# A change to a kernel

A Trainium2 kernel in raw Bass for eight cores. Each change is traced through the code before it is run; then its result is given, and at the end why.

## The inputs

The reference program's inputs, by name, type and shape, before any split over the cores:

~~~text
L0_attn_hidden_states: float32 [4, 4096, 1024]
L0_attn_Wqkv_kernel: float32 [1024, 3072]
L0_attn_Wqkv_bias: float32 [3072]
L0_attn_Wo_kernel: float32 [1024, 1024]
L0_attn_Wo_bias: float32 [1024]
L0_attn_rope_cache: float32 [256, 32, 2]
L0_ffn_W_r: float32 [1024, 1024]
L0_ffn_W_k: float32 [1024, 1024]
L0_ffn_W_v: float32 [1024, 1024]
L0_ffn_mu_r: float32 [1024]
L0_ffn_mu_k: float32 [1024]
~~~

## The kernel

This version passes the check below. Parts that the changes do not touch are left out, as marked.

~~~python
import numpy as np
import ml_dtypes
import concourse.bass as bass
import concourse.mybir as mybir
from concourse.bass_utils import run_bass_kernel_spmd
from contextlib import ExitStack
F32 = mybir.dt.float32
F16 = mybir.dt.float16
BF16 = mybir.dt.bfloat16
AF = mybir.ActivationFunctionType
ALU = mybir.AluOpType
AX = mybir.AxisListType
AP = bass.AP
NH, HD, DM = 16, 64, 1024
NT = 18
FIRST, LAST = 2, 17
GROUPS = {1: [[0, 1], [2, 3, 4, 5], [6, 7, 8, 9], [10, 11, 12, 13], [14, 15, 16, 17]],
# ... lines 18 to 20 left out
PAIRS = {st: [(g, tl[2 * i:2 * i + 2], 256 * i) for g, tl in enumerate(GROUPS[st]) for i in range(len(tl) // 2)]
         for st in GROUPS}
PAIRS_TO = {st: [sum(1 for p in PAIRS[st] if p[0] <= g) for g in range(len(GROUPS[st]))] for st in GROUPS}
XPAR = {1: 0, 3: 1}
def units_of_ffn():
    order, kind_no = {}, {}
    for st in GROUPS:
        n, kn = 0, {"k": 0, "r": 0, "v": 0}
        for b in BLOCKS[st]:
            kind, g = b[0], int(b[1:])
            subs = range(8) if kind == "k" else [(i, js) for i in range(len(GROUPS[st][g])) for js in range(2)]
            for s in subs:
                order[st, kind, g, s] = n
                kind_no[st, kind, g, s] = kn[kind]
                n += 1
                kn[kind] += 1
        for kind in "krv":
            kind_no[st, kind, "all"] = kn[kind]
    return order, kind_no
UN, UK = units_of_ffn()
# ... lines 41 to 48 stand in the diff
    n = LN[key]
    if n < PE_TRANSPOSED:
# ... lines 51 to 72 stand in the diff
    if t < NT:
        u += [("k", 0), ("k", 1)]
        if t >= 1:
            u += [("q", 0), ("q", 1)]
        u += [("v", 0), ("v", 1)]
    if t == 4:
        u += [("b", 0), ("b", 1)]
    if 1 <= t - 4 <= LAST:
# ... lines 81 to 84 left out
U2, EA, EO = {}, {}, {}
U2_LIST = []
for _t in range(STEPS):
    for _u in units_of_step(_t):
        if _u is not None:
            key = (_t,) + _u
            U2[key] = len(U2_LIST)
            U2_LIST.append(key)
            if _u[0] in "bo":
                EO[key] = len(EO) + 1
            else:
                EA[key] = len(EA) + 1
def kv_slot(t):
# ... lines 98 to 106 stand in the diff
    x0_d = dt("x0", [NT * 128, DM], F32, kind="ExternalInput").ap()
    wqkv_d = dt("wqkv", [DM, 3 * DM], F32, kind="ExternalInput").ap()
    wqkvb_d = dt("wqkvb", [1, 3 * DM], F32, kind="ExternalInput").ap()
    bvt_d = dt("bvt", [128, 8], F32, kind="ExternalInput").ap()
    wo_d = dt("wo", [DM, DM], F32, kind="ExternalInput").ap()
    wob_d = dt("wob", [1, DM], F32, kind="ExternalInput").ap()
    wr_d = dt("wr", [DM, DM], F32, kind="ExternalInput").ap()
    wk_d = dt("wk", [DM, DM], F32, kind="ExternalInput").ap()
    wv_d = dt("wv", [DM, DM], F32, kind="ExternalInput").ap()
    mu_d = dt("mu", [128, 16], F32, kind="ExternalInput").ap()
    cs_d = dt("cs", [128, 2, 3, 64], F32, kind="ExternalInput").ap()
    ident_d = dt("identx", [128, 128], F16, kind="ExternalInput").ap()
# ... lines 119 to 130 stand in the diff
    gates_sb = sb("gates_sb", [128, 3, 256], BF16)
    mu_sb = sb("mu_sb", [128, 16], F32)
    negmu = sb("negmu", [128, 16], F32)
# ... lines 134 to 139 stand in the diff
    nall = sb("nall", [128, 128, 2], F32)
    kq = sb("kq", [128, NT + 1, 2], F32)
    cb = sb("cb", [128, NT], F32)
    cbt = sb("cbt", [128, 2], F32)
    nrm = sb("nrm", [128, NH], F32)
    zs = sb("zs", [128, 2, 4], F32)
    rt = sb("rt", [128, 2, 3, 64], F16)
    ffn, att = {}, {}
# ... lines 148 to 154 stand in the diff
                 ("bqk", [128, 2 * DM], F16), ("hfm", [128, 8, 128], F16), ("padA", [128, 1280], F16),
                 ("kT", [128, 6, 8, 128], F16), ("vaug", [128, 6, NH * 65], F16),
                 ("qT", [128, 4, 16, 128], F16), ("probs", [128, 4, 768], BF16),
                 ("attn_tm", [128, 2, DM], F16), ("attnfm", [128, 2, 8, 128], F16),
                 ("bo_in", [1, DM], F16), ("bvt_sb", [128, 8], F16), ("bo16", [128, DM], F16)]
    with ExitStack() as s1:
        for n, s, d in FFN_TILES:
            ffn[n] = s1.enter_context(nc.sbuf_tensor(n, s, d))
    with ExitStack() as s2:
        for n, s, d in ATT_TILES:
            att[n] = s2.enter_context(nc.sbuf_tensor(n, s, d))
    pj = st.enter_context(nc.psum_tensor("pj", [128, 2, 512], F32))
    pv = st.enter_context(nc.psum_tensor("pv", [128, 2, 512], F32))
    sc = st.enter_context(nc.psum_tensor("sc", [128, 2, 1024], F32))
    def bank(st_, n):
        b = (n + (2 if st_ == 3 else 0)) % 8
        if b < 2:
            return pj[:, b, :]
        if b < 4:
            return pv[:, b - 2, :]
# ... lines 175 to 187 stand in the diff
    lnf, d_fm, th, t_sb = ffn["lnf"], ffn["d_fm"], ffn["th"], ffn["t_sb"]
    def gpsimd_program(g):
        own = [0]
# ... lines 191 to 198 stand in the diff
            s = n % 4
            g.wait_ge(S["stt"], n + 1)
# ... lines 201 to 256 stand in the diff
            step(g.tensor_scalar(cbt[:, 0:1], kq[:, a, 0:1], kq[:, b, 0:1], kq[:, c, 0:1], ALU.max, ALU.max))
            g.wait_ge(S["pl"], own[0])
            step(g.tensor_tensor(cbt[:, 1:2], cbt[:, 0:1], kq[:, i + 1, 1:2], ALU.mult))
            g.wait_ge(S["pl"], own[0])
# ... lines 261 to 284 stand in the diff
            if t == 19:
                for u in (4, 5):
# ... lines 287 to 320 stand in the diff
        for sn in ("wq", "wka", "wo", "w3k", "w3r"):
            g.wait_ge(S[sn], 128)
    def sync_program(y):
        def load(ph, t):
            src = x0_d if ph == 1 else xscr
            y.dma_start(xtile(ph, t), src[t * 128:(t + 1) * 128, :]).then_inc(S[ld_sem(ph, t)], 16)
        def ffn_transpose(stg, t):
            p = next(i for i, pr in enumerate(PAIRS[stg]) if t in pr[1])
            o = 16 + 128 * PAIRS[stg][p][1].index(t)
            y.wait_ge(S["ap"], LN[stg, t] + 1)
# ... lines 331 to 333 left out
            y.dma_start(lnf[:, p % 2, :, o:o + 128], ln_tm[:, LN[stg, t] % 2, :], transpose=True
                        ).then_inc(S[tp_of((stg, t))[0]], 16)
        def ffn_store(stg, t):
            g = next(i for i, tl in enumerate(GROUPS[stg]) if t in tl)
            y.wait_ge(S[f"rd_{stg}"], UK[stg, "v", g, (GROUPS[stg][g].index(t), 1)] + 1)
            dst = xscr[t * 128:(t + 1) * 128, :] if stg == 1 else out_d[(t - FIRST) * 128:(t - FIRST + 1) * 128, :]
            y.dma_start(dst, xtile(stg, t)).then_inc(S[sto_sem(stg, t)], 16)
        def load_after_store(ph, t):
            y.wait_ge(S[sto_sem(ph, t - 8)], STO[ph, t - 8])
            if ph == 3:
                y.wait_ge(S[sto_sem(2, t)], STO[2, t])
            load(ph, t)
        def ffn_sync(stg):
# ... lines 347 to 352 stand in the diff
                if g + 2 < len(GROUPS[stg]):
# ... lines 354 to 378 stand in the diff
                if i >= 3:
                    y.wait_ge(S["mu"], U2[i + 2, "o", 1] + 1)
                y.dma_start(att["attnfm"][:, i % 2, :, :], att["attn_tm"][:, i % 2, :], transpose=True
                            ).then_inc(S["ta"], 16)
            if t < NT:
                y.wait_ge(S["rk"], t + 1)
                if t >= 5:
                    y.wait_ge(S["score"], 8 * (t - 4))
                if t == 0:
                    y.wait_ge(S["mu"], 1)
                y.dma_start(att["kT"][:, kv_slot(t), :, :], att["krot"][:, :], transpose=True).then_inc(S["tk"], 16)
            if 1 <= t < NT:
                y.wait_ge(S["rq"], t)
# ... lines 392 to 403 stand in the diff
                            ).then_inc(S[tp_of((2, "H"))[0]], 16)
            if t in (18, 19):
                for u in ((2, 3) if t == 18 else (4, 5)):
                    if u == 2:
                        y.wait_ge(S["tk"], 16 * NT)
                        y.wait_ge(S["tq"], 16 * (NT - 1))
                        y.wait_ge(S["mu"], U2[LAST, "v", 1] + 1)
# ... lines 411 to 414 left out
        for t in range(LAST - 7, LAST + 1):
            y.wait_ge(S[sto_sem(3, t)], STO[3, t])
    def transposed(a, t):
        p = t // 2
        a.wait_ge(S["tpe"], t + 1)
        if p == 2:
            a.wait_ge(S["mxr_1"], 1)
            a.wait_ge(S["pc_1"], 2)
        a.activation(lnf[:, p % 2, :, 16 + 128 * (t % 2):144 + 128 * (t % 2)],
                     sc[:, t % 2, :].rearrange("p (c n) -> p c n", c=8), AF.Copy).then_inc(S["tev"], 1)
    def ffn_act(a, stg):
        for b in BLOCKS[stg]:
            kind, g = b[0], int(b[1:])
# ... lines 428 to 434 left out
            if kind == "k":
                kf = kfb[g % 2]
                for j in range(8):
                    u = UK[stg, "k", g, j]
                    a.wait_ge(S[f"mk_{stg}"], u + 1)
                    if j == 0 and g >= 2:
                        m = len(GROUPS[stg][g - 2]) - 1
                        a.wait_ge(S[f"mv_{stg}"], UK[stg, "v", g - 2, (m, 1)] + 1)
                    a.activation(kf[:, j, 0:n], bank(stg, UN[stg, "k", g, j])[:, 0:n], AF.Relu
                                 ).then_inc(S[f"ek_{stg}"], 1)
                    if j >= 2 and j % 2 == 0:
                        a.wait_ge(S[f"ek_{stg}"], u)
                        a.activation(kf[:, j - 2:j, 0:n], kf[:, j - 2:j, 0:n], AF.Square
                                     ).then_inc(S[f"sq_{stg}"], 1)
                a.wait_ge(S[f"ek_{stg}"], UK[stg, "k", g, 7] + 1)
                a.activation(kf[:, 6:8, 0:n], kf[:, 6:8, 0:n], AF.Square).then_inc(S[f"sq_{stg}"], 1)
            elif kind == "r":
                for i in range(len(GROUPS[stg][g])):
                    for js in range(2):
                        a.wait_ge(S[f"mr_{stg}"], UK[stg, "r", g, (i, js)] + 1)
                        if g >= 1 and i == 0 and js == 0:
                            m = len(GROUPS[stg][g - 1]) - 1
# ... lines 457 to 462 stand in the diff
        load(0)
        load(1)
        a.dma_start(ident[:, :], ident_d).then_inc(S["idn"], 16)
        load(2)
        load(3)
        for o, i in ((mu_sb[:, :], mu_d), (bsel_sb[:, :], bsel_d), (gates_sb[:, :, :], gates_d)):
            a.dma_start(o, i).then_inc(S["cst"], 16)
        a.dma_start(t_sb[:, 0, 0:384], cs_d.rearrange("p a b d -> p (a b d)")).then_inc(S["cst"], 16)
        for t in range(4, 8):
            load(t)
        ffn_act(a, 1)
        for t in range(STEPS):
            i = t - 3
            for n in range(8):
                if 1 <= i <= LAST:
# ... lines 478 to 483 left out
                    a.activation(att["probs"][:, p % 4, :], sc[:, p % 2, 0:768], AF.Exp,
                                 bias=cb[:, i:i + 1], scale=0.125).then_inc(S["exp"], 1)
                un = units_of_step(t)
                u = un[n] if n < len(un) else None
                if u is not None and u[0] in "kqv":
                    name, js = u
                    key = (t, name, js)
                    src = pj[:, U2[key] % 2, :]
                    a.wait_ge(S["mu"], U2[key] + 1)
                    if name == "k":
# ... lines 494 to 496 left out
                        dst = att["k_tm"][:, 512 * js:512 * (js + 1)]
                    elif name == "q":
# ... lines 499 to 501 left out
                        dst = att["q_tm"][:, 512 * js:512 * (js + 1)]
                    else:
                        if t == 0:
                            a.wait_ge(S["zero"], 1)
                        if t >= 5:
# ... lines 507 to 512 stand in the diff
                        a.wait_ge(S["qn"], t - 1)
                    a.activation(att["sqn"][:, :], att["k_tm"][:, :], AF.Square).then_inc(S["sqk"], 1)
                if n == 5 and 1 <= t < NT:
                    a.wait_ge(S["qb"], t)
                    a.wait_ge(S["kn"], t + 1)
                    a.activation(att["sqn"][:, :], att["q_tm"][:, :], AF.Square).then_inc(S["sqq"], 1)
        ffn_act(a, 3)
    own = [0]
    def step(inst):
        own[0] += 1
        return inst.then_inc(S["dve"], 1)
    def stats(v, key):
        n = LN[key]
        ph, t = key
        if t == "H":
            v.wait_ge(S["eo"], EO[5, "o", 1])
            x = xtile(2, 1)
        else:
            v.wait_ge(S[ld_sem(ph, t)], LD[ph, t])
            x = xtile(ph, t)
        for h in range(2):
            step(v.bn_stats(bns[:, n % 2, 6 * h:6 * h + 6], x[:, 512 * h:512 * (h + 1)]))
        v.wait_ge(S["dve"], own[0])
        v.bn_aggr(mv[:, n % 4, 0:2], bns[:, n % 2, :]).then_inc(S["stt"], 1)
    def apply(v, key):
        n = LN[key]
        x = xtile(2, 1) if key[1] == "H" else xtile(*key)
        v.wait_ge(S["rs"], n + 1)
        if n >= 2:
            sem, val = tp_of(LN_LIST[n - 2])
            v.wait_ge(S[sem], val)
        v.tensor_scalar(ln_tm[:, n % 2, :], x, mv[:, n % 4, 0:1], mv[:, n % 4, 3:4], ALU.subtract, ALU.mult
                        ).then_inc(S["ap"], 1)
    def mix_delta(v, stg, p):
        g, tl, o = PAIRS[stg][p]
# ... lines 548 to 550 left out
        for t in tl:
            sem, val = tp_of((stg, t))
            v.wait_ge(S[sem], val)
        if stg == 1 and p == 0:
            v.memset(col, 0.0).then_inc(S["pc_1"], 1)
        elif stg == 3 and p == 0:
            v.wait_ge(S["hc"], 1)
            v.tensor_copy(col, AP(hcol, 0, [[8, 128], [1, 8], [1, 1]])).then_inc(S["pc_3"], 1)
        elif tl[0] == FIRST:
            v.wait_ge(S["cst"], 64)
            v.tensor_scalar(col, end, bsel_sb[:, 0:1], None, ALU.mult).then_inc(S[f"pc_{stg}"], 1)
# ... lines 562 to 565 left out
    def mix_part(v, stg, p, which, lo, hi):
        g, tl, o = PAIRS[stg][p]
        b = p % 2
        dst = (xkb if which == "k" else xrb)[(g + XPAR[stg]) % 2]
        moff = 8 if which == "k" else 0
        if lo == 0:
            v.wait_ge(S["dve"], own[0])
            if g >= 2:
                last = 7 if which == "k" else (len(GROUPS[stg][g - 2]) - 1, 1)
                v.wait_ge(S[f"m{which}_{stg}"], UK[stg, which, g - 2, last] + 1)
        for c in range(lo, hi):
            inst = v.scalar_tensor_tensor(dst[:, c, o:o + 256], d_fm[:, c, :], negmu[:, moff + c:moff + c + 1],
# ... lines 578 to 584 left out
    def norm_pair(v, stg, a, b):
        stats(v, (stg, a))
        stats(v, (stg, b))
        apply(v, (stg, a))
        apply(v, (stg, b))
    def v_block(v, stg, g):
        n = len(GROUPS[stg][g])
        def residual(i, js):
# ... lines 593 to 595 left out
            v.scalar_tensor_tensor(x, t_sb[:, u % 2, :], 0.25, x, ALU.mult, ALU.add).then_inc(S[f"rd_{stg}"], 1)
        before = None
        for i in range(n):
            for js in range(2):
                u = UK[stg, "v", g, (i, js)]
                v.wait_ge(S[f"er_{stg}"], UK[stg, "r", g, (i, js)] + 1)
# ... lines 602 to 609 left out
                before = (i, js)
        residual(*before)
    def ffn_groups(v, stg):
        G = GROUPS[stg]
        for g in range(len(G)):
            v_block(v, stg, g)
            if g + 2 < len(G):
                tl = G[g + 2]
                for i in range(0, len(tl), 2):
                    norm_pair(v, stg, tl[i], tl[i + 1])
# ... lines 620 to 626 stand in the diff
        v.memset(row0[:, :], 0.0).then_inc(S["one"], 1)
        v.wait_ge(S["one"], 1)
        v.memset(row0[0:1, :], 1.0)
        v.memset(consts[:, 1:2], 0.5).then_inc(S["pre"], 1)
        norm_pair(v, 1, 0, 1)
        norm_pair(v, 1, 2, 3)
        v.wait_ge(S["cst"], 64)
        step(v.tensor_scalar(negmu[:, :], mu_sb[:, :], 1.0, None, ALU.subtract))
        v.tensor_copy(rt[:, 0, :, :], AP(t_sb, 0, [[1024, 128], [64, 3], [1, 64]]))
        v.tensor_scalar(rt[:, 1, :, 0:32], AP(t_sb, 192, [[1024, 128], [64, 3], [1, 32]]), -1.0, None, ALU.mult)
        step(v.tensor_copy(rt[:, 1, :, 32:64], AP(t_sb, 224, [[1024, 128], [64, 3], [1, 32]])))
        mix(v, 1, 0)
        norm_pair(v, 1, 4, 5)
        mix(v, 1, 1)
        mix(v, 1, 2)
# ... lines 642 to 649 stand in the diff
            gi = 1 if i == FIRST else (2 if i == LAST else 0)
            edge = AP(att["probs"], (p % 4) * 768, [[4 * 768, 128], [512, 2], [128, 2], [1, 128]])
            msk = AP(gates_sb, gi * 256, [[768, 128], [128, 2], [0, 2], [1, 128]])
            v.wait_ge(S["exp"], p + 1)
            v.tensor_tensor(edge, edge, msk, ALU.mult).then_inc(S["gate"], 1)
        def norm(i, r):
            q = 4 * (i - 1) + r
            src = lambda off, w: AP(pv, (q % 2) * 512 + off, [[1024, 128], [65, 4], [1, w]])
            v.wait_ge(S["pvd"], 8 * (i - 1) + 2 * r + 2)
            step(v.tensor_scalar(zs[:, 0, :], src(64, 1), 1e-30, None, ALU.max))
            v.wait_ge(S["dve"], own[0])
            step(v.reciprocal(zs[:, 1, :], zs[:, 0, :]))
            v.wait_ge(S["dve"], own[0])
            if r == 0 and i >= 3:
                v.wait_ge(S["ta"], 16 * (i - 2))
            v.tensor_tensor(AP(att["attn_tm"], (i % 2) * DM + 256 * r, [[2 * DM, 128], [64, 4], [1, 64]]), src(0, 64),
                            AP(zs, 4, [[8, 128], [1, 4], [0, 64]]), ALU.mult).then_inc(S["nm"], 1)
# ... lines 667 to 675 left out
        def k_bias(t):
            v.wait_ge(S["ea"], EA[t, "k", 1])
            if t == 0:
                v.wait_ge(S["gb"], 16)
# ... lines 680 to 684 left out
        def k_rope_b(t):
            v.wait_ge(S["dve"], own[0])
            if t >= 1:
                v.wait_ge(S["tk"], 16 * t)
            v.tensor_tensor(att["krot"][:, :], att["t1"][:, :], att["t2"][:, :], ALU.add).then_inc(S["rk"], 1)
# ... lines 690 to 696 left out
        def q_rope_b(t):
            v.wait_ge(S["dve"], own[0])
            if t >= 2:
                v.wait_ge(S["tq"], 16 * (t - 1))
            v.tensor_tensor(AP(att["qrot"], 0, [[2 * DM, 128], [256, 8], [192, 2], [1, 64]]),
                            heads(att["t1"], 0), heads(att["t2"], 0), ALU.add).then_inc(S["rq"], 1)
        def max_norm(src, dst, sem, ready, val):
            v.wait_ge(S[ready], val)
            step(v.tensor_reduce(nrm[:, :], src[:, :].rearrange("p (h d) -> p h d", h=NH), AX.X, ALU.add))
            v.wait_ge(S["dve"], own[0])
            v.tensor_reduce(dst, nrm[:, :], AX.X, ALU.max).then_inc(S[sem], 1)
        def spread_norms(t):
            v.wait_ge(S["nr"], 16 * (t + 1))
            v.tensor_reduce(kq[:, t, :], nall[:, :, :].rearrange("p k b -> p b k"), AX.X, ALU.max
                            ).then_inc(S["kq"], 1)
        def out_half(t, js):
            h = slice(512 * js, 512 * (js + 1))
            if t == 4:
                v.wait_ge(S["gc"], 32)
                v.wait_ge(S["mu"], U2[t, "b", js] + 1)
                v.tensor_tensor(att["bo16"][0:1, h], pj[0:1, U2[t, "b", js] % 2, :], att["bo_in"][:, h], ALU.add
                                ).then_inc(S["eo"], 1)
            elif 1 <= t - 4 <= LAST:
                x = xtile(2, t - 4)[:, h]
                v.wait_ge(S["mu"], U2[t, "o", js] + 1)
                v.tensor_tensor(x, pj[:, U2[t, "o", js] % 2, :], x, ALU.add).then_inc(S["eo"], 1)
        def attended(i):
            return 1 <= i <= LAST
        for t in range(STEPS):
            i = t - 3
            out_half(t - 1, 1)
            if attended(i):
# ... lines 729 to 740 stand in the diff
                norm(i - 1, 3)
            if t < NT:
                k_bias(t)
                k_rope_a(t)
            if t == 18:
                stats(v, (3, 2))
                stats(v, (3, 3))
            if t == 19:
                stats(v, (3, 4))
# ... lines 750 to 798 left out
            if t == 7:
                sem, val = tp_of((2, "H"))
                v.wait_ge(S[sem], val)
                v.tensor_scalar(AP(hcol, 0, [[8, 128], [1, 8], [1, 1]]),
                                AP(att["hfm"], 127, [[8 * 128, 128], [128, 8], [1, 1]]),
                                bsel_sb[:, 0:1], None, ALU.mult).then_inc(S["hc"], 1)
# ... lines 805 to 810 left out
    def transpose(t, i):
        t.wait_ge(S["ap"], i + 1)
        if i == 0:
            t.wait_ge(S["idn"], 16)
        if i >= 2:
            t.wait_ge(S["tev"], i - 1)
        for c in range(8):
            last = t.matmul(sc[:, i % 2, 128 * c:128 * (c + 1)], ln_tm[:, i % 2, 128 * c:128 * (c + 1)], ident[:, :],
# ... lines 819 to 825 stand in the diff
            n = 128 * len(tl)
            xp = (g + XPAR[stg]) % 2
            subs = range(8) if kind == "k" else [(i, js) for i in range(len(tl)) for js in range(2)]
            if stg == 1 and b == "k0":
                for i in range(4):
# ... lines 831 to 835 left out
            for s in subs:
                u = UN[stg, kind, g, s]
                first = s in (0, (0, 0))
                if kind == "k" and first:
                    t.wait_ge(S[f"mxk_{stg}"], PAIRS_TO[stg][g])
                if kind == "r" and first:
                    t.wait_ge(S[f"mxr_{stg}"], PAIRS_TO[stg][g])
                if kind == "v" and first:
                    t.wait_ge(S[f"sq_{stg}"], 4 * (g + 1))
                if g == 0 and stg == 1 and kind == "k" and s in (0, 4):
                    t.wait_ge(S["wk0" if s == 0 else "wk1"], 16)
                if g == 0 and stg == 1 and kind == "r" and s in ((0, 0), (0, 1)):
                    t.wait_ge(S["wr0" if s == (0, 0) else "wr1"], 16)
                if g == 0 and stg == 1 and kind == "v" and first:
                    t.wait_ge(S["wv"], 16)
                if g == 0 and stg == 3 and kind in "kr" and first:
                    t.wait_ge(S["w3k" if kind == "k" else "w3r"], 128)
# ... lines 853 to 859 left out
                elif stg == 3:
                    t.wait_ge(S["exp"], 8 * LAST)
                    t.wait_ge(S["nm"], 4 * LAST)
                    if u >= 6:
                        t.wait_ge(S["eo"], EO[21, "o", u - 6])
# ... lines 865 to 877 stand in the diff
        ffn_pe(t, 1)
        def scores(i, n):
            p = 8 * (i - 1) + n
            if n == 0:
                t.wait_ge(S["tk"], 16 * min(i + 2, NT))
# ... lines 883 to 885 left out
            for ci, w in enumerate(window(i)):
                last = t.matmul(sc[:, p % 2, 256 * ci:256 * (ci + 1)], att["kT"][:, kv_slot(w), n, :],
                                att["qT"][:, i % 4, 2 * n:2 * n + 2, :], start=True, stop=True)
            last.then_inc(S["score"], 1)
        def values(i, n):
# ... lines 891 to 893 left out
            if n == 0:
                t.wait_ge(S["ea"], EA[min(i + 1, LAST), "v", 1])
            if n % 2 == 0 and q >= 2:
                t.wait_ge(S["nm"], q - 1)
            for e in range(2):
                h = 2 * n + e
                for ci, w in enumerate(window(i)):
                    last = t.matmul(pv[:, q % 2, 65 * (h % 4):65 * (h % 4) + 65],
# ... lines 902 to 904 left out
            last.then_inc(S["pvd"], 1)
        def unit(s, name, js):
            key = (s, name, js)
            u = U2[key]
            if s == 0 and js == 0:
                t.wait_ge(S["wka" if name == "k" else "wva"], 128 if name == "k" else 16)
# ... lines 911 to 918 stand in the diff
            if name == "o" and js == 0:
                t.wait_ge(S["ta"], 16 * (s - 4))
                if s == 5:
                    t.wait_ge(S["eo"], EO[4, "b", 1])
            if u < 2:
                t.wait_ge(S["ev_1"], UK[1, "v", "all"])
            elif U2_LIST[u - 2][1] in "bo":
                t.wait_ge(S["eo"], EO[U2_LIST[u - 2]])
            else:
                t.wait_ge(S["ea"], EA[U2_LIST[u - 2]])
            ps = pj[:, u % 2, :]
# ... lines 930 to 945 stand in the diff
            un = units_of_step(s)
            for n in range(8):
                if 1 <= s - 3 <= LAST:
                    scores(s - 3, n)
                if n < len(un) and un[n] is not None:
                    unit(s, *un[n])
                p = 8 * (s - 4) + n - 2
                if 0 <= p < 8 * LAST:
# ... lines 954 to 973 left out
def host_prep(inputs):
# ... lines 975 to 977 left out
    wo = np.ascontiguousarray(inputs["L0_attn_Wo_kernel"], dtype=np.float32)
# ... lines 979 to 982 left out
    wv = np.ascontiguousarray(inputs["L0_ffn_W_v"], dtype=np.float32).T.copy()
# ... lines 984 to 991 left out
    mu = np.concatenate([mu_r.reshape(8, 128).T, mu_k.reshape(8, 128).T], axis=1).copy()
# ... lines 993 to 999 left out
    last = np.concatenate([gA, np.zeros_like(gC)], axis=1)
    in_maps = []
    for core in range(8):
# ... lines 1003 to 1029 left out
    for core in range(8):
# ... lines 1031 to 1033 left out
~~~

## The check

Each version is built for the chip and then run in the instruction-level simulator with its race detector on. The run must end, and the outputs must be finite and agree with the reference within bounds. A version can fail by a data race, a semaphore race, a deadlock, NaN or inf, wrong values, a read of memory that it has not written, or a refusal by the build. The simulator fills memory that was never written with NaN and refuses most reads of bytes that still belong to an earlier tile.

## Change 1, to the kernel above

~~~diff
--- before.py
+++ after.py
@@ -41,8 +41,7 @@
 ORDER_KIND = {st: [None] * sum(1 for key in UN if key[0] == st) for st in GROUPS}
 for _key, _n in UN.items():
     ORDER_KIND[_key[0]][_n] = (_key[1], UK[_key])
-LN_LIST = [(1, t) for t in range(NT)] + [(2, t) for t in range(8)] + [(2, "H")] + [(2, t) for t in range(8, NT)]
-LN_LIST += [(3, t) for t in range(FIRST, LAST + 1)]
+LN_LIST = [(1, t) for t in range(NT)] + [(2, "H")] + [(3, t) for t in range(FIRST, LAST + 1)]
 LN = {key: n for n, key in enumerate(LN_LIST)}
 PE_TRANSPOSED = 6
 def tp_of(key):
@@ -51,22 +50,23 @@
         return "tev", n + 1
     return f"tp{n % 2}", 16 * ((n - PE_TRANSPOSED) // 2 + 1)
 def slot(ph, t):
-    return t % 8 if ph == 1 else (t + 2) % 8
-def slot_counts(plan):
-    count, at = [0] * 8, {}
+    if ph == 1:
+        return t % 8
+    return t % 4 if ph == 2 else [4, 5, 6, 7, 2, 3, 0, 1][(t - FIRST) % 8]
+def ld_sem(ph, t):
+    kind = {1: "ld", 2: "lg", 3: "lh" if t < FIRST + 8 else "le"}[ph]
+    return f"{kind}{slot(ph, t)}"
+def sto_sem(ph, t):
+    return f"{ {1: 'sto', 2: 'stg', 3: 'ste'}[ph]}{slot(ph, t)}"
+def counts(plan, sem_of):
+    count, at = {}, {}
     for ph, t in plan:
-        count[slot(ph, t)] += 16
-        at[ph, t] = count[slot(ph, t)]
+        sem = sem_of(ph, t)
+        count[sem] = count.get(sem, 0) + 16
+        at[ph, t] = count[sem]
     return at
-BY_POOL = [(2, t) for t in range(NT)] + [(3, t) for t in range(FIRST, FIRST + 8)]
-LD = slot_counts([(1, t) for t in range(NT)] + [(3, t) for t in range(FIRST + 8, LAST + 1)])
-LD.update(slot_counts(BY_POOL))
-STO = slot_counts([(1, t) for t in range(NT)] + [(3, t) for t in range(FIRST, LAST + 1)])
-STO.update(slot_counts([(2, t) for t in range(FIRST, LAST + 1)]))
-def ld_sem(ph, t):
-    return f"{'ldg' if (ph, t) in BY_POOL else 'ld'}{slot(ph, t)}"
-def sto_sem(ph, t):
-    return f"{'stg' if ph == 2 else 'sto'}{slot(ph, t)}"
+LD = counts([(1, t) for t in range(NT)] + [(2, t) for t in range(1, NT)] + [(3, t) for t in range(FIRST, LAST + 1)], ld_sem)
+STO = counts([(1, t) for t in range(NT)] + [(ph, t) for ph in (2, 3) for t in range(FIRST, LAST + 1)], sto_sem)
 STEPS = 22
 def units_of_step(t):
     u = []
@@ -98,9 +98,6 @@
     return 5 if t == 1 else t % 5
 def window(i):
     return [0, 1, 2] if i == 1 else [i - 1, i, i + 1 if i < LAST else 1]
-SLOT_R, SLOT_K, SLOT_V, SLOT_Q2, SLOT_K2 = 0, 1, 2, 3, 4
-SLOT_V2, SLOT_O2 = SLOT_K, SLOT_R
-SLOTS = {1: dict(k=SLOT_K, r=SLOT_R, v=SLOT_V), 3: dict(k=SLOT_K2, r=SLOT_Q2, v=SLOT_V)}
 def build_nc():
     nc = bass.Bass("TRN2", target_bir_lowering=False)
     dt = nc.dram_tensor
@@ -119,12 +116,24 @@
     gates_d = dt("gates", [128, 3, 256], BF16, kind="ExternalInput").ap()
     bsel_d = dt("bsel", [128, 1], F32, kind="ExternalInput").ap()
     out_d = dt("out", [16 * 128, DM], F32, kind="ExternalOutput").ap()
+    ln2scr = dt("ln2scr", [NT * 128, DM], F16).ap()
     xscr = dt("xscr", [NT * 128, DM], F32).ap()
     nscr = dt("nscr", [NT + 1, 256], F32).ap()
     st = ExitStack()
     sb = lambda n, s, d: st.enter_context(nc.sbuf_tensor(n, s, d))
-    xs_sb = sb("xs_sb", [128, 8, DM], F32)
-    w_sb = sb("w_sb", [128, 5, 8, DM], F16)
+    x_lo = sb("x_lo", [128, 4, DM], F32)
+    with ExitStack() as s0:
+        x_hi = s0.enter_context(nc.sbuf_tensor("x_hi", [128, 4, DM], F32))
+    w3k_sb = sb("w3k_sb", [128, 8, DM], F16)
+    with ExitStack() as s0:
+        x_v = s0.enter_context(nc.sbuf_tensor("x_v", [128, 4, DM], F32))
+    wk_sb = sb("wk_sb", [128, 8, DM], F16)
+    wr_sb = sb("wr_sb", [128, 8, DM], F16)
+    wv_sb = sb("wv_sb", [128, 8, DM], F16)
+    wq_sb = sb("wq_sb", [128, 8, DM], F16)
+    wka_sb = sb("wka_sb", [128, 8, DM], F16)
+    FFN_W = {1: dict(k=wk_sb, r=wr_sb, v=wv_sb), 3: dict(k=w3k_sb, r=wka_sb, v=wv_sb)}
+    ATT_W = dict(q=wq_sb, k=wka_sb, v=wk_sb, o=wr_sb)
     ln_tm = sb("ln_tm", [128, 2, DM], F16)
     ident = sb("ident", [128, 128], F16)
     row0 = sb("row0", [128, 128], F16)
@@ -134,6 +143,7 @@
     bsel_sb = sb("bsel_sb", [128, 1], F32)
     bns = sb("bns", [128, 2, 12], F32)
     mv = sb("mv", [128, 4, 4], F32)
+    mv2 = sb("mv2", [128, 4, 8], F32)
     consts = sb("consts", [128, 2], F32)
     hcol = sb("hcol", [128, 8], F16)
     knq = sb("knq", [128, NT + 1, 2], F32)
@@ -148,7 +158,8 @@
     FFN_TILES = [("lnf", [128, 2, 8, 272], F16), ("d_fm", [128, 8, 256], F16),
                  ("xk1", [128, 8, 512], F16), ("xr1", [128, 8, 512], F16),
                  ("kf1", [128, 8, 512], F16), ("xk0", [128, 8, 512], F16), ("xr0", [128, 8, 512], F16),
-                 ("kf0", [128, 8, 512], F16), ("th", [128, 4, DM], F32), ("t_sb", [128, 2, 512], F32)]
+                 ("kf0", [128, 8, 512], F16), ("th", [128, 4, DM], F32), ("t_sb", [128, 2, 512], F32),
+                 ("ln2_tm", [128, 2, DM], F16)]
     ATT_TILES = [("ln2fm", [128, 2, 8, 128], F16), ("k_tm", [128, DM], F16), ("q_tm", [128, DM], F16),
                  ("krot", [128, DM], F16), ("qrot", [128, 2 * DM], F16), ("t1", [128, DM], F16),
                  ("t2", [128, DM], F16), ("sqn", [128, DM], BF16),
@@ -175,13 +186,18 @@
         return sc[:, (b - 4) // 2, 512 * (b % 2):512 * (b % 2) + 512]
     names = ["cst", "idn", "wk0", "wk1", "wr0", "wr1", "wv", "wq", "wka", "wva", "wo", "w3k", "w3r", "gb", "gc", "tpe", "tev",
              "tp0", "tp1", "stt", "rs", "ap", "dve", "pl", "pre", "hc"]
-    names += [f"{n}{i}" for n in ("ld", "sto", "ldg", "stg") for i in range(8)]
+    names += sorted({ld_sem(*k) for k in LD} | {sto_sem(*k) for k in STO})
+    names += ["s2", "rs2", "ap2", "j2", "l2s0", "l2s1", "l2f0", "l2f1"]
     for stg in (1, 3):
         names += [f"{n}_{stg}" for n in ("pc", "mxk", "mxr", "mk", "mr", "mv", "ek", "er", "sq", "ev", "rd")]
     names += ["mu", "ea", "eo", "kb", "qb", "rk", "rq", "sqk", "sqq", "one", "kn", "qn", "nw", "nr", "kq", "cb", "zero",
               "tk", "tq", "ta", "score", "exp", "gate", "pvd", "nm"]
     S = {n: st.enter_context(nc.semaphore(n)) for n in names}
-    xtile = lambda ph, t: xs_sb[:, slot(ph, t), :]
+    def xtile(ph, t):
+        n = slot(ph, t)
+        if n < 4:
+            return x_lo[:, n, :]
+        return (x_hi if ph == 1 else x_v)[:, n - 4, :]
     xkb = [ffn["xk0"], ffn["xk1"]]
     xrb = [ffn["xr0"], ffn["xr1"]]
     kfb = [ffn["kf0"], ffn["kf1"]]
@@ -191,8 +207,8 @@
         def step(inst):
             own[0] += 1
             return inst.then_inc(S["pl"], 1)
-        def weights(sl, src, cols, sem, lo=0, n=DM):
-            g.dma_start(w_sb[:, sl, :, lo:lo + n],
+        def weights(dst, src, cols, sem, lo=0, n=DM):
+            g.dma_start(dst[:, :, lo:lo + n],
                         AP(src.tensor, cols + lo, [[src.shape[1], 128], [128 * src.shape[1], 8], [1, n]])
                         ).then_inc(S[sem], 16)
         def rstd(n):
@@ -201,56 +217,65 @@
             step(g.tensor_scalar(mv[:, s, 2:3], mv[:, s, 1:2], 1e-5, None, ALU.add))
             g.wait_ge(S["pl"], own[0])
             g.tensor_tensor(mv[:, s, 3:4], mv[:, s, 2:3], consts[:, 0:1], ALU.pow).then_inc(S["rs"], 1)
-        def chunk(sl, src, cols, c, sem):
-            g.dma_start(w_sb[:, sl, c, :], AP(src.tensor, c * 128 * src.shape[1] + cols, [[src.shape[1], 128], [1, DM]])
+        def rstd2(t):
+            c = lambda k: mv2[:, t % 4, k:k + 1]
+            g.wait_ge(S["s2"], t + 1)
+            step(g.tensor_scalar(c(2), c(0), 1.0 / DM, None, ALU.mult))
+            step(g.tensor_scalar(c(4), c(1), 1.0 / DM, 1e-5, ALU.mult, ALU.add))
+            g.wait_ge(S["pl"], own[0])
+            step(g.tensor_tensor(c(3), c(2), c(2), ALU.mult))
+            g.wait_ge(S["pl"], own[0])
+            step(g.tensor_tensor(c(7), c(4), c(3), ALU.subtract))
+            g.wait_ge(S["pl"], own[0])
+            step(g.tensor_tensor(c(5), c(7), consts[:, 0:1], ALU.pow))
+            g.wait_ge(S["pl"], own[0])
+            g.tensor_scalar(c(6), c(2), c(5), -1.0, ALU.mult, ALU.mult).then_inc(S["rs2"], 1)
+        def chunk(dst, src, cols, c, sem):
+            g.dma_start(dst[:, c, :], AP(src.tensor, c * 128 * src.shape[1] + cols, [[src.shape[1], 128], [1, DM]])
                         ).then_inc(S[sem], 16)
         def load(ph, t):
             src = xscr[t * 128:(t + 1) * 128, :]
             g.dma_start(xtile(ph, t), src).then_inc(S[ld_sem(ph, t)], 16)
         g.wait_ge(S["ld0"], 16)
         g.wait_ge(S["ld1"], 16)
-        weights(SLOT_K, wk_d, 0, "wk0", 0, 512)
+        weights(wk_sb, wk_d, 0, "wk0", 0, 512)
         g.wait_ge(S["pre"], 1)
         for n in range(2):
             rstd(n)
-        weights(SLOT_K, wk_d, 0, "wk1", 512, 512)
-        weights(SLOT_R, wr_d, 0, "wr0", 0, 512)
-        weights(SLOT_R, wr_d, 0, "wr1", 512, 512)
+        weights(wk_sb, wk_d, 0, "wk1", 512, 512)
+        weights(wr_sb, wr_d, 0, "wr0", 0, 512)
+        weights(wr_sb, wr_d, 0, "wr1", 512, 512)
         for n in range(2, 4):
             rstd(n)
-        weights(SLOT_V, wv_d, 0, "wv")
+        weights(wv_sb, wv_d, 0, "wv")
         for n in range(4, 6):
             rstd(n)
         done = 0
-        for gr in (2, 3, 4):
+        for gr in range(len(GROUPS[1])):
             for t in GROUPS[1][gr]:
-                rstd(LN[1, t])
-            g.wait_ge(S["pc_1"], PAIRS_TO[1][gr])
-            upto = {2: 5, 3: 10, 4: 16}[gr]
-            for c in range(done, upto):
-                if c < 8:
-                    chunk(SLOT_K2, wqkv_d, DM, c, "wka")
-                else:
-                    chunk(SLOT_Q2, wqkv_d, 0, c - 8, "wq")
-            done = upto
-        for t in range(4):
-            g.wait_ge(S[sto_sem(1, t + 10)], STO[1, t + 10])
-            g.wait_ge(S[sto_sem(1, t)], STO[1, t])
-            load(2, t)
-        for t in range(2):
-            rstd(LN[2, t])
-        g.wait_ge(S["mxr_1"], len(PAIRS[1]))
-        g.dma_start(att["bqk"][:, :], AP(wqkvb_d.tensor, 0, [[0, 128], [1, 2 * DM]])).then_inc(S["gb"], 16)
-        g.wait_ge(S["mk_1"], UK[1, "k", "all"])
-        weights(SLOT_V2, wqkv_d, 2 * DM, "wva")
+                rstd2(t)
+            if gr + 2 < len(GROUPS[1]):
+                for t in GROUPS[1][gr + 2]:
+                    rstd(LN[1, t])
+                g.wait_ge(S["pc_1"], PAIRS_TO[1][gr + 2])
+                upto = {0: 5, 1: 10, 2: 16}[gr]
+                for c in range(done, upto):
+                    if c < 8:
+                        chunk(wka_sb, wqkv_d, DM, c, "wka")
+                    else:
+                        chunk(wq_sb, wqkv_d, 0, c - 8, "wq")
+                done = upto
+            if gr == 3:
+                g.wait_ge(S["mxr_1"], len(PAIRS[1]))
+                g.dma_start(att["bqk"][:, :], AP(wqkvb_d.tensor, 0, [[0, 128], [1, 2 * DM]])).then_inc(S["gb"], 16)
+                g.wait_ge(S["mk_1"], UK[1, "k", "all"])
+                weights(wk_sb, wqkv_d, 2 * DM, "wva")
         g.wait_ge(S["mr_1"], UK[1, "r", "all"])
         g.wait_ge(S["rd_1"], UK[1, "v", "all"])
+        g.wait_ge(S["l2s0"], 16 * (NT // 2))
+        g.wait_ge(S["l2s1"], 16 * (NT // 2))
         g.dma_start(att["bo_in"][:, :], wob_d).then_inc(S["gc"], 16)
         g.dma_start(att["bvt_sb"][:, :], bvt_d).then_inc(S["gc"], 16)
-        for t in range(4, 8):
-            g.wait_ge(S[sto_sem(1, t + 10)], STO[1, t + 10])
-            g.wait_ge(S[sto_sem(1, t)], STO[1, t])
-            load(2, t)
         def stabiliser(i):
             a, b, c = window(i)
             g.wait_ge(S["kq"], i + 2)
@@ -261,24 +286,30 @@
             step(g.tensor_tensor(cbt[:, 0:1], cbt[:, 1:2], consts[:, 1:2], ALU.pow))
             g.wait_ge(S["pl"], own[0])
             g.tensor_scalar(cb[:, i:i + 1], cbt[:, 0:1], -0.125, None, ALU.mult).then_inc(S["cb"], 1)
-        def w3_chunk(c):
-            if c < 8:
-                chunk(SLOT_K2, wk_d, 0, c, "w3k")
-            else:
-                chunk(SLOT_Q2, wr_d, 0, c - 8, "w3r")
         for t in range(STEPS):
-            if t >= 1 and t + 1 < NT:
-                rstd(LN[2, t + 1])
             if FIRST <= t - 5 <= LAST:
                 j = t - 5
                 g.wait_ge(S["eo"], EO[t - 1, "o", 1])
                 g.dma_start(xscr[j * 128:(j + 1) * 128, :], xtile(2, j)).then_inc(S[sto_sem(2, j)], 16)
             if t < 4:
                 for c in (2 * t, 2 * t + 1):
-                    chunk(SLOT_O2, wo_d, 0, c, "wo")
-            if t == 4:
-                g.wait_ge(S["ap"], LN[2, 0] + 1)
-                load(2, 8)
+                    chunk(wr_sb, wo_d, 0, c, "wo")
+            if 1 <= t - 3 <= LAST:
+                j = t - 3
+                old = {1: 17, 2: 10, 3: 11, 4: 16}
+                if j in old:
+                    g.wait_ge(S[sto_sem(1, old[j])], STO[1, old[j]])
+                elif j == 5:
+                    g.wait_ge(S["ap"], LN[2, "H"] + 1)
+                else:
+                    g.wait_ge(S[sto_sem(2, j - 4)], STO[2, j - 4])
+                g.wait_ge(S[sto_sem(1, j)], STO[1, j])
+                load(2, j)
+            if 5 <= t < 13:
+                if t == 5:
+                    for u in range(12, 16):
+                        g.wait_ge(S[sto_sem(1, u)], STO[1, u])
+                chunk(w3k_sb, wk_d, 0, t - 5, "w3k")
             if t == 18:
                 for u in (2, 3):
                     rstd(LN[3, u])
@@ -287,34 +318,30 @@
                     rstd(LN[3, u])
             if 1 <= t - 2 <= LAST:
                 stabiliser(t - 2)
-            if 10 <= t + 3 < NT:
-                g.wait_ge(S[sto_sem(2, t - 5)], STO[2, t - 5])
-                load(2, t + 3)
-            if t >= 15:
-                g.wait_ge(S[sto_sem(2, t - 5)], STO[2, t - 5])
-                g.wait_ge(S[sto_sem(2, t - 13)], STO[2, t - 13])
-                load(3, t - 13)
             if t == 6:
                 rstd(LN[2, "H"])
-                g.wait_ge(S["ap"], LN[2, "H"] + 1)
-                load(2, 9)
             if t == LAST:
-                g.wait_ge(S["mu"], U2[LAST, "q", 1] + 1)
-                for c in range(2):
-                    w3_chunk(c)
-            if t in (18, 19, 20):
+                g.wait_ge(S["mu"], U2[LAST, "v", 1] + 1)
+                for u in range(2, 6):
+                    g.wait_ge(S[sto_sem(2, u)], STO[2, u])
+                    load(3, u)
+            if t in (18, 19):
                 for m in range(4):
                     g.wait_ge(S["score"], 8 * (t - 4) + 2 * m + 2)
-                    w3_chunk(2 + 4 * (t - 18) + m)
-            if t == 21:
-                for c in (14, 15):
-                    w3_chunk(c)
+                    chunk(wka_sb, wr_d, 0, 4 * (t - 18) + m, "w3r")
+            if t in (19, 20, 21):
+                u = t - 13
+                g.wait_ge(S[sto_sem(2, t - 5)], STO[2, t - 5])
+                g.wait_ge(S[sto_sem(2, u)], STO[2, u])
+                load(3, u)
         g.wait_ge(S["eo"], EO[21, "o", 1])
         g.dma_start(xscr[LAST * 128:(LAST + 1) * 128, :], xtile(2, LAST)).then_inc(S[sto_sem(2, LAST)], 16)
+        for u in (6, 7):
+            rstd(LN[3, u])
         g.wait_ge(S[sto_sem(2, LAST)], STO[2, LAST])
         g.wait_ge(S[sto_sem(2, 9)], STO[2, 9])
         load(3, 9)
-        for u in range(6, LAST + 1):
+        for u in range(8, LAST + 1):
             rstd(LN[3, u])
         for sn in ("wk0", "wk1", "wr0", "wr1", "wv", "wva"):
             g.wait_ge(S[sn], 16)
@@ -347,6 +374,10 @@
             for g in range(len(GROUPS[stg])):
                 for t in GROUPS[stg][g]:
                     ffn_store(stg, t)
+                    if stg == 1:
+                        y.wait_ge(S["ap2"], t + 1)
+                        y.dma_start(ln2scr[t * 128:(t + 1) * 128, :], ffn["ln2_tm"][:, t % 2, :]
+                                    ).then_inc(S[f"l2s{t % 2}"], 16)
                 for t in GROUPS[stg][g]:
                     if t + 8 <= LAST:
                         load_after_store(stg, t + 8)
@@ -354,25 +385,19 @@
                     for t in GROUPS[stg][g + 2]:
                         ffn_transpose(stg, t)
                 if stg == 1 and g == 3:
+                    y.wait_ge(S["mxr_1"], len(PAIRS[1]))
                     for t in range(2):
-                        y.wait_ge(S["ap"], LN[2, t] + 1)
-                        if t == 0:
-                            y.wait_ge(S["mxr_1"], len(PAIRS[1]))
-                        y.dma_start(att["ln2fm"][:, t % 2, :, :], ln_tm[:, LN[2, t] % 2, :], transpose=True
-                                    ).then_inc(S[tp_of((2, t))[0]], 16)
+                        ln2_transpose(t)
+        def ln2_transpose(t):
+            y.wait_ge(S[f"l2s{t % 2}"], 16 * (t // 2 + 1))
+            if t >= 2:
+                y.wait_ge(S["mu"], U2[t - 2, "v", 1] + 1)
+            y.dma_start(att["ln2fm"][:, t % 2, :, :], ln2scr[t * 128:(t + 1) * 128, :], transpose=True
+                        ).then_inc(S[f"l2f{t % 2}"], 16)
         ffn_sync(1)
         for t in range(STEPS):
-            if 1 <= t <= NT + 1:
-                y.wait_ge(S["nw"], 16 * t)
-                if t >= 2:
-                    y.wait_ge(S["kq"], t - 1)
-                y.dma_start(nall[:, :, :], AP(nscr.tensor, 256 * (t - 1), [[0, 128], [2, 128], [1, 2]])
-                            ).then_inc(S["nr"], 16)
             if t >= 1 and t + 1 < NT:
-                y.wait_ge(S["ap"], LN[2, t + 1] + 1)
-                y.wait_ge(S["mu"], U2[t - 1, "v", 1] + 1)
-                y.dma_start(att["ln2fm"][:, (t + 1) % 2, :, :], ln_tm[:, LN[2, t + 1] % 2, :], transpose=True
-                            ).then_inc(S[tp_of((2, t + 1))[0]], 16)
+                ln2_transpose(t + 1)
             if 1 <= t - 4 <= LAST:
                 i = t - 4
                 y.wait_ge(S["nm"], 4 * i)
@@ -392,12 +417,6 @@
                 if t >= 5:
                     y.wait_ge(S["score"], 8 * (t - 4))
                 y.dma_start(att["qT"][:, t % 4, :, :], att["qrot"][:, :], transpose=True).then_inc(S["tq"], 16)
-            if t <= NT:
-                y.wait_ge(S["kn"], min(t + 1, NT))
-                if t >= 2:
-                    y.wait_ge(S["qn"], t - 1)
-                y.dma_start(nscr[t:t + 1, :].rearrange("a (p b) -> (a p) b", b=2), knq[:, t, :]
-                            ).then_inc(S["nw"], 16)
             if t == 6:
                 y.wait_ge(S["ap"], LN[2, "H"] + 1)
                 y.dma_start(att["hfm"][:, :, :], ln_tm[:, LN[2, "H"] % 2, :], transpose=True
@@ -457,6 +476,28 @@
                             a.wait_ge(S[f"ev_{stg}"], UK[stg, "v", g - 1, (m, 1)] + 1)
                         a.activation(th[:, i, 512 * js:512 * (js + 1)], bank(stg, UN[stg, "r", g, (i, js)]),
                                      AF.Tanh, scale=0.5).then_inc(S[f"er_{stg}"], 1)
+            elif stg == 1:
+                tl = GROUPS[1][g]
+                for i, t in enumerate(tl):
+                    sums2(a, t)
+                    if i % 2 == 1:
+                        apply2(a, t - 1)
+                        apply2(a, t)
+    def sums2(a, t):
+        out = ffn["ln2_tm"][:, t % 2, :]
+        g = next(i for i, tl in enumerate(GROUPS[1]) if t in tl)
+        a.wait_ge(S["rd_1"], UK[1, "v", g, (GROUPS[1][g].index(t), 1)] + 1)
+        if t >= 2:
+            a.wait_ge(S[f"l2s{t % 2}"], 16 * (t // 2))
+        if t >= 4:
+            a.wait_ge(S["rs2"], t - 3)
+        a.activation(out, xtile(1, t), AF.Copy, accum_out=mv2[:, t % 4, 0:1]).then_inc(S["j2"], 1)
+        a.wait_ge(S["j2"], t + 1)
+        a.activation(out, xtile(1, t), AF.Square, accum_out=mv2[:, t % 4, 1:2]).then_inc(S["s2"], 1)
+    def apply2(a, t):
+        a.wait_ge(S["rs2"], t + 1)
+        a.activation(ffn["ln2_tm"][:, t % 2, :], xtile(1, t), AF.Identity, bias=mv2[:, t % 4, 6:7],
+                     scale=mv2[:, t % 4, 5:6]).then_inc(S["ap2"], 1)
     def scalar_program(a):
         def load(t):
             a.dma_start(xtile(1, t), x0_d[t * 128:(t + 1) * 128, :]).then_inc(S[ld_sem(1, t)], 16)
@@ -507,6 +548,18 @@
                             a.wait_ge(S["pvd"], 8 * (t - 4))
                         dst = AP(att["vaug"], kv_slot(t) * NH * 65 + 65 * 8 * js, [[6 * NH * 65, 128], [65, 8], [1, 64]])
                     a.activation(dst, src, AF.Copy).then_inc(S["ea"], 1)
+                if n == 1 and 1 <= t <= NT + 1:
+                    a.wait_ge(S["nw"], 16 * t)
+                    if t >= 2:
+                        a.wait_ge(S["kq"], t - 1)
+                    a.dma_start(nall[:, :, :], AP(nscr.tensor, 256 * (t - 1), [[0, 128], [2, 128], [1, 2]])
+                                ).then_inc(S["nr"], 16)
+                if n == 6 and t <= NT:
+                    a.wait_ge(S["kn"], min(t + 1, NT))
+                    if t >= 2:
+                        a.wait_ge(S["qn"], t - 1)
+                    a.dma_start(nscr[t:t + 1, :].rearrange("a (p b) -> (a p) b", b=2), knq[:, t, :]
+                                ).then_inc(S["nw"], 16)
                 if n == 3 and t < NT:
                     a.wait_ge(S["kb"], t + 1)
                     if t >= 2:
@@ -620,7 +673,9 @@
                 for i in range(len(tl) // 2):
                     mix(v, stg, PAIRS_TO[stg][g + 1] + i)
             if stg == 1 and g == 3:
-                norm_pair(v, 2, 0, 1)
+                v.wait_ge(S["mr_1"], UK[1, "r", 4, (0, 0)])
+                v.memset(att["qrot"][:, :], 0.0)
+                v.memset(att["bo16"][:, :], 0.0)
     def vector_program(v):
         v.memset(consts[:, 0:1], -0.5)
         v.memset(knq[:, :, :], 0.0)
@@ -642,8 +697,6 @@
         ffn_groups(v, 1)
         v.wait_ge(S["mr_1"], UK[1, "r", "all"])
         v.wait_ge(S["mk_1"], UK[1, "k", "all"])
-        v.memset(att["qrot"][:, :], 0.0)
-        v.memset(att["bo16"][:, :], 0.0)
         v.memset(AP(att["vaug"], 64, [[6 * NH * 65, 128], [65, 6 * NH], [1, 1]]), 1.0).then_inc(S["zero"], 1)
         def gate(i, n):
             p = 8 * (i - 1) + n
@@ -729,12 +782,8 @@
                 gate(i, 0)
             if attended(i - 1):
                 norm(i - 1, 2)
-            if t >= 1 and t + 1 < NT:
-                stats(v, (2, t + 1))
             if attended(i):
                 gate(i, 1)
-            if t >= 1 and t + 1 < NT:
-                apply(v, (2, t + 1))
             if attended(i):
                 gate(i, 2)
             if attended(i - 1):
@@ -819,7 +868,7 @@
                             start=True, stop=True)
         last.then_inc(S["tpe"], 1)
     def ffn_pe(t, stg):
-        W = SLOTS[stg]
+        W = FFN_W[stg]
         for b in BLOCKS[stg]:
             kind, g = b[0], int(b[1:])
             tl = GROUPS[stg][g]
@@ -865,13 +914,13 @@
                 ps = bank(stg, u)
                 for c in range(8):
                     if kind == "k":
-                        last = t.matmul(ps[:, 0:n], w_sb[:, W["k"], c, 128 * s:128 * (s + 1)], xkb[xp][:, c, 0:n],
+                        last = t.matmul(ps[:, 0:n], W["k"][:, c, 128 * s:128 * (s + 1)], xkb[xp][:, c, 0:n],
                                         start=(c == 0), stop=(c == 7))
                     else:
                         i, js = s
                         src = xrb[xp] if kind == "r" else kfb[g % 2]
                         last = t.matmul(ps, src[:, c, 128 * i:128 * (i + 1)],
-                                        w_sb[:, W[kind], c, 512 * js:512 * (js + 1)],
+                                        W[kind][:, c, 512 * js:512 * (js + 1)],
                                         start=(c == 0), stop=(c == 7))
                 last.then_inc(S[f"m{kind}_{stg}"], 1)
     def tensor_program(t):
@@ -911,8 +960,7 @@
             if s == 1 and name == "q" and js == 0:
                 t.wait_ge(S["wq"], 128)
             if name == "k" and js == 0:
-                sem, val = tp_of((2, s))
-                t.wait_ge(S[sem], val)
+                t.wait_ge(S[f"l2f{s % 2}"], 16 * (s // 2 + 1))
             if name == "b" and js == 0:
                 t.wait_ge(S["wo"], 128)
                 t.wait_ge(S["gc"], 32)
@@ -930,16 +978,15 @@
             for c in range(8):
                 cols = slice(512 * js, 512 * (js + 1))
                 if name == "b":
-                    last = t.matmul(ps[0:1, :], att["bvt_sb"][:, c:c + 1], w_sb[:, SLOT_O2, c, cols],
+                    last = t.matmul(ps[0:1, :], att["bvt_sb"][:, c:c + 1], ATT_W["o"][:, c, cols],
                                     start=(c == 0), stop=(c == 7))
                 elif name == "o":
                     if c == 0:
                         t.matmul(ps, row0[:, :], att["bo16"][:, cols], start=True, stop=False)
-                    last = t.matmul(ps, att["attnfm"][:, (s - 4) % 2, c, :], w_sb[:, SLOT_O2, c, cols],
+                    last = t.matmul(ps, att["attnfm"][:, (s - 4) % 2, c, :], ATT_W["o"][:, c, cols],
                                     start=False, stop=(c == 7))
                 else:
-                    sl = {"k": SLOT_K2, "q": SLOT_Q2, "v": SLOT_V2}[name]
-                    last = t.matmul(ps, att["ln2fm"][:, s % 2, c, :], w_sb[:, sl, c, cols],
+                    last = t.matmul(ps, att["ln2fm"][:, s % 2, c, :], ATT_W[name][:, c, cols],
                                     start=(c == 0), stop=(c == 7))
             last.then_inc(S["mu"], 1)
         for s in range(STEPS):
~~~

### Trace

1. Hunks in order.
- LN_LIST: 18 phase-1 keys, (2,"H"), then 16 phase-3 keys. `slot`, `ld_sem`, `sto_sem`, `LD` and `STO` are rebuilt. Phase 2 now uses four x slots.
- SBUF: `x_lo`, `x_hi` (under `w3k_sb`), `x_v` (under `wk_sb`), one tile per weight, `mv2`, `ln2_tm`; DRAM `ln2scr`.
- Semaphores s2, rs2, ap2, j2, l2s0/1, l2f0/1 and the names lg, lh, le, ste. `xtile` is redirected.
- GpSimd: `rstd2`, new order of chunks and of phase-2 and phase-3 loads.
- Sync: stores to `ln2scr`, `ln2_transpose`; the nscr/nall DMAs move to ACT.
- ACT: `sums2`, `apply2`.
- DVE: qrot/bo16 memsets move earlier; `norm_pair(v, 2, 0, 1)` and the per-step `stats`/`apply` for phase 2 go.
- PE: weight names, and the wait for ln2fm becomes l2f.

2. Space. The weights and x took 32 + 80 = 112 KiB; now x_lo and six weights at 16 KiB each give 112 KiB. FFN tiles: 8704+4096+6*8192+16384+4096+4096 = 86528 bytes. ATT tiles from the printed list, ending at bo16: 88784. The larger region is unchanged, so only `mv2` (128 bytes) is added. Adding the other printed tiles gives about 212332 bytes against about 212,800 (about 208 KiB). Rounding small tiles to 32 bytes leaves about 350 bytes. It fits.

3. Aliases. `x_hi` shares bytes with `w3k_sb`. Do the chunks at t=5 overwrite live x? GpSimd waits for sto of tiles 12 to 15, the last tiles in slots 4 to 7. ACT's reads are covered by `g.wait_ge(S["l2s0"], 16 * (NT // 2))` and its l2s1 twin, 9 stores each = 144. `x_v` shares bytes with `wk_sb`: phase 2 uses slots 0 to 3 only, and load(3,2..5) follows `g.wait_ge(S["mu"], U2[LAST, "v", 1] + 1)`, the last read of the attention V weight. Both close.

4. ATT over FFN. bqk (20480-24576) lies over xk1 and xr1. GpSimd at gr=3 has run rstd2(13), which needs s2 >= 14, hence rd_1 of tile 13, hence the r3 and v3 matmuls. Closed. qrot (10240-14336) lies over d_fm and xk1. `v.wait_ge(S["mr_1"], UK[1, "r", 4, (0, 0)])` is 4+24=28, so r3 is complete. Group 4 was mixed during the g=2 trip of `ffn_groups`, with v_block(3) behind it on the DVE queue. BLOCKS is left out, so the place of k3 relative to r4 is not printed. bo16 starts at 86736, beyond the FFN tiles. bo_in and attnfm overlap ln2_tm; bo_in waits for both l2s, and attnfm follows through gc, the b unit and pvd.

5. LN2 chain. Does `sums2(4)` hang? It waits l2s0 >= 32, the stores of tiles 0 and 2. Tile 2's store needs ap2 >= 3, and apply2(2) is issued before sums2(4). It closes. Column 0/1 reuse at t+4 waits `rs2 >= t-3`. GpSimd at gr=0 waits for s2 >= 2 before rstd of group 2. DVE runs v_block(0) before normalising group 2, so v0 must already precede k2 on PE, and the wait is satisfiable. Every dependent pow and subtract in rstd2 has a `pl` wait. `y.wait_ge(S["ap2"], t + 1)` precedes the load of t+8, so ACT has finished reading the slot.

6. LN numbering. (2,"H") is n=18: tp0, value 16*7=112, from n=6,8,...,18, seven increments. rstd order is 0..17, H, then 3/2, 3/3, 3/4, ...: rs counts match.

7. Phase-2 slot reuse. j=1 waits sto of tile 17 (slot 1), j=2 tile 10, j=3 tile 11, j=4 tile 16 (slot 0). j=5 waits for the apply of H, which reads slot 1; j=6 waits STO[2,2]. Last, j=17 waits STO[2,13]. Phase 3: (3,6) goes to slot 2 after store 14, (3,7) to slot 3 after 15, (3,8) to slot 0 after 16, (3,9) to slot 1 after 17. Overwrite of old data is guarded.

8. Now the opposite direction: who waits for a phase-2 load to arrive? The writer is `g.dma_start(xtile(ph, t), src).then_inc(S[ld_sem(ph, t)], 16)`, on lg1 for (2,1), issued at GpSimd step t=4. The reader is DVE in `out_half`: `x = xtile(2, t - 4)[:, h]`, `v.wait_ge(S["mu"], U2[t, "o", js] + 1)`, `v.tensor_tensor(x, pj[...], x, ALU.add)`. It has no wait on lg.

9. How was that ordered before? Through `stats`, with `v.wait_ge(S[ld_sem(ph, t)], LD[ph, t])`: norm_pair(2,0,1) and the per-step `stats(v, (2, t + 1))` ran on DVE steps ahead of the projection. Both calls are removed. The remaining phase-2 stats call is "H", whose branch waits `eo` and skips the load wait.

10. Could another path order it? The o unit on PE waits ta, eo or ea, and wo via the b unit; none comes from the load. GpSimd runs `stabiliser` after issuing the load and raises cb, but this shows issue only. The Trainium skill (DMA page) says only the full semaphore increment means the data has landed, and that placing DMAs on the same queue or engine is not a substitute for waiting on it. The lg semaphores occur in no printed wait other than through `stats`. Lines 750 to 798 are left out and unchanged; the old program had no need of such a wait there.

11. Run it: load(2,1) is issued at step 4, and DVE adds at step 5 (js=0) and step 6 (js=1). Load(2,2) at step 5 is used at step 6. Middle: load(2,9) at 12, used at 13. Last: load(2,17) at 20, used at 21. Each time a DMA write and a DVE read-modify-write of the same x_lo bytes are unordered. The later `xscr` store waits `eo` only, so it too lacks an edge to the load.

12. Remaining places. ln2fm reads wait l2f 16*(s//2+1), and the transposes wait l2s and the v unit of t-2. ACT's nall DMA waits nw 16*t, raised by its own step t-1. The PE weight names match FFN_W and ATT_W. Nothing there comes earlier.

13. Weighing: the missing load wait is present on every schedule, from the first projected tile. Timing might let the data arrive in time, but no semaphore orders it, so the race detector should report the DMA write of `x_lo` against the DVE add. A data race is the forecast; stale values would be the alternative symptom.

Verdict before the run: it fails with a data race (chance of passing: 4 in 100).

### Result

The version failed with a data race.

~~~text
RaceCondition: Single-core race (core 0)
READ(x_lo) without proper synchronization with prior op WRITE(x_lo) that updates lg1 to 16, but this READ only waited on lg1 >= 0. The prior op is SDMA packets on SWDGE queue 0 (qPoolDynamic) engines 0,1,2,3,4,5,6,7,8,9,10,11,12,13,14,15 (#33 on engine 0).
Prior Instruction I-9298 :  PL DMACopy out=[dt.float32@x_lo_set+1024:[[4096, 128], [1, 1024]]] in=[dt.float32@xscr_set+131072:[[1024, 128], [1, 1024]]] queue=qPoolDynamic mode=Copy oob_is_err=True cce_op=AluOpType.bypass single_packet=False ant_dge_precooked=False  update:S[lg1]+=16
Current Instruction I-5872 : DVE TensorTensor out=[dt.float32@x_lo_set+1024:[[4096, 128], [1, 512]]] in=[dt.float32@pj_set:[[1024, 128], [1, 512]], dt.float32@x_lo_set+1024:[[4096, 128], [1, 512]]] op=AluOpType.add  update:S[eo]++1
~~~

## Trying a fix

Steps 8 to 11 found this fault. The prior DMA, out `x_lo_set+1024`, raising `lg1` by 16, is `load(2, 1)`; the DVE read of 512 columns is `out_half(5, 0)`, whose `lg1 >= 0` confirms that no load wait remains. `out_half` must supply it for every tile.

~~~diff
--- before.py
+++ after.py
@@ -772,4 +772,5 @@
             elif 1 <= t - 4 <= LAST:
                 x = xtile(2, t - 4)[:, h]
+                v.wait_ge(S[ld_sem(2, t - 4)], LD[2, t - 4])
                 v.wait_ge(S["mu"], U2[t, "o", js] + 1)
                 v.tensor_tensor(x, pj[:, U2[t, "o", js] % 2, :], x, ALU.add).then_inc(S["eo"], 1)
~~~

Each DVE add now waits for the full count of its own tile, and `eo` carries that order to the `xscr` store. The load for tile j is issued at GpSimd step j + 3, before the DVE add of step j + 4, so no cycle is visible. The next load on each `lg` semaphore follows a store or the apply of H, so the count is ordered. Space is unchanged. The risk is a second fault in the moved memsets or left-out lines. Chance of passing: 80 in 100.

The patched version passed the check.

The run confirms that the missing wait was the whole of what the check found; the patched version was not run on a chip. The patch cures the fault. The wait in the js = 1 half adds no order, since the same DVE queue has already waited for that tile's load in the js = 0 half. The move of the normalisation to ACT stays whole. The forecast's DVE step for the js = 0 add rests on a left-out call.

## Why change 1 failed

The deciding rule is in the Trainium skill's DMA page: only the full semaphore increment shows that the data has landed. Before the change, `norm_pair(v, 2, 0, 1)` and `stats(v, (2, t + 1))` waited for each phase-2 load on DVE, ahead of the add. A chip has no such ordering either, so a late load could give a wrong sum or overwrite it; the failing version was not run on one.

The trace in hindsight. The forecast was right. Step 8 decided it, and step 9 named the removed protection.

Step 7 holds, j=5 included: the printed branch waits `ap` and then the phase-1 store of tile 5, and no phase-2 store is needed because tile 1 has none (stores begin at FIRST = 2). Step 5 has a slip of index: it says "Column 0/1 reuse at t+4 waits `rs2 >= t-3`", but in the code it is tile t, reusing the columns of tile t-4, that waits `rs2` >= t-3; its conclusion that the chain closes is unaffected.

Step 4 leaves the order in BLOCKS open, and step 10 rests partly on the left-out lines 750 to 798. The failure settles the doubt in step 10: no left-out line ordered the load. The patched version's pass agrees with step 12, which found no other missing wait.

To carry over. When a change moves a computation to another engine, list every semaphore wait in the removed calls and check whether later accesses on the old engine relied on them, here an in-place add that relied on the load wait inside `stats`.
